# A change to a kernel

A Trainium2 kernel in raw Bass. Each change is traced through the code before it is run; then its result is given, and at the end why.

## The inputs

From the reference program:

~~~python
kernel_name = 'mk_macaron_d2_jaxref_r8_692c98'
~~~

The reference program's inputs, by name, type and shape:

~~~text
L0_attn_x: float32 [4, 1024, 128]
L0_attn_Wi: float32 [128, 128]
L0_attn_bi: float32 [128]
L0_attn_Wh: float32 [128, 128]
L0_attn_bh: float32 [128]
L0_ffn_w_up: float32 [512, 128]
L0_ffn_w_down: float32 [128, 512]
L1_attn_guidance_trajectories: float32 [64, 128]
L1_ffn_attn_mask: bool [512, 512]
L1_ffn_Wg: float32 [128, 16]
L1_ffn_Wq: float32 [16, 128, 64]
L1_ffn_bq: float32 [16, 64]
L1_ffn_Wkv: float32 [16, 128, 128]
L1_ffn_bkv: float32 [16, 128]
L1_ffn_Wo: float32 [16, 64, 128]
L1_ffn_bo: float32 [128]
L1_ffn_ln_g: float32 [128]
L1_ffn_ln_b: float32 [128]
~~~

## The kernel

This version passes the check below. Parts that the changes do not touch are left out, as marked.

~~~python
import math
from contextlib import ExitStack
import concourse.bass as bass
from concourse import mybir
fp32 = mybir.dt.float32
fp16 = mybir.dt.float16
bf16 = mybir.dt.bfloat16
ALU = mybir.AluOpType
ACT = mybir.ActivationFunctionType
P = 128
BATCH = 4
TIME = 1024
D = 128
FF = 512
BLOCKS = FF // P
STEPS = P // BATCH
TILES = TIME * BATCH // P
# ... lines 18 to 21 left out
MAG_EPS = 1e-6
# ... lines 23 to 25 left out
LO = 2048.0
def build(nc, x, wup_t, wdown_t, wi_t, wh_t, b_i, b_h, guides, ln_g, ln_b, ident32, ident16, diag_mask,
          window_mats, window_eps, out):
    ctx = ExitStack()
    with ctx:
        def sb(name, shape, dt=fp32):
            return ctx.enter_context(nc.sbuf_tensor(name, shape, dt))
        def bank(name, dt=fp32):
# ... lines 34 to 38 left out
        down_w = sb("down_w", [P, BLOCKS * D], fp16)
        wh_parts = sb("wh_parts", [P, 3, P], bf16)
        wh_low = sb("wh_low", [P, P], fp16)
        wi_parts = sb("wi_parts", [P, 3, P], bf16)
# ... lines 43 to 46 left out
        id32 = sb("id32", [P, P])
        id16 = sb("id16", [P, P], fp16)
# ... lines 49 to 59 left out
        w32 = sb("w32", [P, 2, FF])
        wtmp = sb("wtmp", [P, 2, FF])
        absum = sb("absum", [P, 2])
        warm = sb("warm", [P, 1])
        thr = sb("thr", [P, 4])
        rw32 = sb("rw32", [P, 2, P])
        rtmp = sb("rtmp", [P, 2, P])
# ... lines 67 to 76 left out
        guess = [sb(f"guess{i}", [P, P], fp16) for i in range(2)]
        h_lo = [sb(f"h_lo{i}", [P, P], fp16) for i in range(2)]
        h_near = [sb(f"h_near{i}", [P, P], fp16) for i in range(2)]
        xi16 = sb("xi16", [P, P], fp16)
        F = {}
        for s in ("pre", "post"):
            F[s] = dict(
                bn=sb(s + "_bn", [P, 6]), mv=sb(s + "_mv", [P, 3]), sd=sb(s + "_sd", [P, 2]),
# ... lines 85 to 87 left out
                g_parts=sb(s + "_g_parts", [P, BLOCKS, 2, P], fp16), junk=sb(s + "_junk", [P, 2 * P]),
                ss=sb(s + "_ss", [P, 1]), rms=sb(s + "_rms", [P, 1]), rden=sb(s + "_rden", [P, 1]),
                rs=sb(s + "_rs", [P, 1]))
        ln_bn, ln_mv, ln_r = sb("ln_bn", [P, 6]), sb("ln_mv", [P, 3]), sb("ln_r", [P, 1])
        xn = sb("xn", [P, D])
        xn_hi, xn_lo = sb("xn_hi", [P, P], fp16), sb("xn_lo", [P, P], fp16)
        x1 = [sb(f"x1_{i}", [P, D]) for i in range(2)]
        x2 = [sb(f"x2_{i}", [P, D]) for i in range(2)]
# ... lines 96 to 98 left out
        N1 = dict(bn=sb("n1_bn", [P, 6]), mv=sb("n1_mv", [P, 3]), r=sb("n1_r", [P, 1]), t=sb("n1_t", [P, D]),
                  xb=sb("n1_xb", [P, D]))
        N2 = dict(bn=sb("n2_bn", [P, 6]), mv=sb("n2_mv", [P, 3]), r=sb("n2_r", [P, 1]), t=sb("n2_t", [P, D]),
                  xb=sb("n2_xb", [P, D]))
        e_bn, e_mv, e_r = sb("e_bn", [P, 6]), sb("e_mv", [P, 3]), sb("e_r", [P, 1])
# ... lines 104 to 109 stand in the diff
        unit = sb("unit", [P, D])
        u_hi, u_lo = sb("u_hi", [P, P], fp16), sb("u_lo", [P, P], fp16)
        th, omt, rec, ex = (sb(n, [P, P]) for n in ("th", "omt", "rec", "ex"))
        ex_hi, ex_lo = sb("ex_hi", [P, P], fp16), sb("ex_lo", [P, P], fp16)
# ... lines 114 to 117 left out
        Z = [bank("Z0"), bank("Z1")]
        HF = bank("HF")
        U = [bank("U0"), bank("U1")]
        ZP = bank("ZP")
        DN = bank("DN")
        TA = bank("TA")
        down_bank = {"pre": DN, "post": U[0]}
        T, A, T_pre = TA[:, 0:P], TA[:, 2 * P:2 * P + D + 1], DN[:, 0:P]
        S = {}
# ... lines 127 to 130 left out
        for n in ("lnbn", "lnmv", "lnve", "lnr", "xn", "xnT", "xnhi", "xnlo", "hT", "x2",
                  "n1bn", "n1mv", "n1ve", "n1r", "n1t", "n1xb", "x4", "ebn", "emv", "eve", "er", "emb",
                  "shift", "diff", "mag2", "mag", "magc", "irec", "imag", "mw", "c1", "unit", "unitT",
                  "uhi", "ulo", "dots", "th", "omt", "rec0", "rec1", "ex", "exhi", "exlo", "infl", "rsum", "c2",
                  "vn", "v", "vhi", "vlo", "win", "wden", "wrec", "wscale", "x5", "n2bn", "n2mv", "n2ve", "n2r",
# ... lines 136 to 142 stand in the diff
        near_ready, zp_ready, guess_ready = S["near"], S["zp"], S["guess"]
        block = ctx.enter_context(nc.Block())
        def after(eng, name, n):
            if isinstance(n, int) and n <= 0:
                return
            eng.wait_ge(S[name], n)
        def tile_of(t):
            return X[:, bass.ds(t * D, D)]
        def stages(r, only=None):
# ... lines 152 to 156 left out
        def after_recurrence():
# ... lines 158 to 160 left out
            for k in range(STEPS):
                placed.append((k, TILES, "last", k))
                placed.append((behind_first(k), TILES, "traj", k))
                placed.append((43 + k, TILES + 1, "last", k))
                placed.append((k + (31 if k <= 10 else 29), TILES + 1, "traj", k))
                placed.append((60 + k, TILES + 2, "last", k))
# ... lines 167 to 172 stand in the diff
            return min(r + 2, TILES) if isinstance(r, int) else r + 2
        @block.sync
        def _(sp):
            def moves(r, par, k, only=None):
# ... lines 177 to 183 stand in the diff
                        sp.dma_start(emb_before[0:BATCH, :], emb[par][0:BATCH, :]).then_inc(S["shift"], 16)
                if k == 12 and traj and r - 1 < TILES:
                    after(sp, "diff", n_b)
                    sp.dma_start(emb_before[0:BATCH, :], emb[par][P - BATCH:P, :]).then_inc(S["shift"], 16)
                if k == 10 and last:
                    after(sp, "x6", n_c)
                    sp.sem_inc(S["passed_sp"], 1)
                    sp.dma_start(out[bass.ds(row, P), :], X[:, bass.ds(col, D)]).then_inc(S["stored"], 16)
            sp.dma_start(X[:, 0:D], x[0:P, :]).then_inc(S["in_x0"], 16)
            sp.dma_start(w32[:, 0, :], wup_t).then_inc(S["in_up"], 16)
            sp.dma_start(id32[:], ident32).then_inc(S["in_id"], 16)
            sp.dma_start(w32[:, 1, :].rearrange("p (b d) -> p b d", b=BLOCKS),
                         wdown_t.rearrange("(b p) d -> p b d", p=P)).then_inc(S["in_down"], 16)
            sp.dma_start(rw32[:, 0, :], wi_t).then_inc(S["in_r"], 16)
            sp.dma_start(rw32[:, 1, :], wh_t).then_inc(S["in_r"], 16)
# ... lines 199 to 201 left out
            for c in range(4):
# ... lines 203 to 205 left out
                if c == 0:
                    sp.dma_start(id16[:], ident16).then_inc(S["in_i16"], 16)
# ... lines 208 to 223 left out
        def _(pool):
# ... lines 225 to 230 left out
            def bias_parts():
# ... lines 232 to 236 left out
                nc.gpsimd.tensor_tensor(brest[:], bsum[:], bpart[:, 0, :], ALU.subtract).then_inc(S["bsplit"], 1)
# ... lines 238 to 240 left out
                nc.gpsimd.tensor_tensor(bpart[:, 2, :], brest[:], bpart[:, 1, :], ALU.subtract).then_inc(S["bsplit"], 1)
                pool.wait_ge(S["in_id"], 16)
                pool.wait_ge(S["bsplit"], 5)
                for row in range(3):
                    nc.gpsimd.tensor_tensor(bpart[:, row, :], bpart[:, row, :],
                                            id32[:, row:row + 1].to_broadcast([P, P]),
                                            ALU.mult).then_inc(S["bsplit"], 1)
                pool.wait_ge(S["bsplit"], 7)
                nc.gpsimd.tensor_tensor(bias_rows[:], bpart[:, 0, :], bpart[:, 1, :], ALU.add).then_inc(S["bsplit"], 1)
                pool.wait_ge(S["bsplit"], 9)
                nc.gpsimd.tensor_tensor(bias_rows[:], bias_rows[:], bpart[:, 2, :], ALU.add).then_inc(S["biased"], 1)
            def g_low(s, n, half):
                f = F[s]
                after(pool, s + f"g{half}", n)
                b = slice(2 * half, 2 * half + 2)
                nc.gpsimd.tensor_tensor(
                    f["g_parts"][:, b, 1, :], f["g"][:, half * 256:half * 256 + 256].rearrange("p (b c) -> p b c", b=2),
                    f["g_parts"][:, b, 0, :], ALU.subtract).then_inc(S[s + f"glo{half}"], 1)
            def root(dst, src, exponent, need, made, n):
                after(pool, need, n)
                nc.gpsimd.tensor_tensor(dst, src, exponent, ALU.pow).then_inc(S[made], 1)
# ... lines 262 to 268 stand in the diff
                if k == 3 and first:
                    root(F["post"]["sd"][:], F["post"]["mv"][:, 1:3], p_half[:], "postve", "postsd", n_a)
                if k == 4 and traj:
                    root(e_r[:], e_mv[:, 2:3], p_mhalf[:], "eve", "er", n_b)
                if k == 5 and last:
                    after(pool, "x5", n_c)
# ... lines 275 to 304 stand in the diff
                    if r == 1:
                        after(pool, "lnready", 2)
                    after(pool, "posty", n_a)
                    nc.gpsimd.tensor_tensor(N1["xb"][:], x3[:], half_b[:], ALU.add).then_inc(S["n1xb"], 1)
# ... lines 309 to 314 left out
                iteration(r, r % 2)
            for r, stage, k in after_recurrence():
                fill(r, r % 2, k, stage)
        @block.scalar
# ... lines 319 to 334 stand in the diff
            def gelu_high(s, n, half):
                after(act, s + f"up{half}", n)
                nc.scalar.activation(F[s]["g_parts"][:, 2 * half:2 * half + 2, 0, :],
                                     U[half][:, 0:256].rearrange("p (b c) -> p b c", b=2), ACT.Gelu)
            def gelu_full(s, n, half):
                nc.scalar.activation(F[s]["g"][:, half * 256:half * 256 + 256], U[half][:, 0:256],
                                     ACT.Gelu).then_inc(S[s + f"g{half}"], 1)
# ... lines 342 to 347 stand in the diff
                    gelu_high("pre", n_pre, 0)
                if k == 8 and first:
                    high(F["post"]["a_hi"][:], T, "postxsT", "posta_hi", n_a)
                if k == 9 and pre:
                    gelu_full("pre", n_pre, 0)
                if k == 10 and pre:
                    gelu_high("pre", n_pre, 1)
                if k == 11 and pre:
# ... lines 356 to 362 stand in the diff
                    gelu_full("post", n_a, 0)
                if k == 15 and traj:
                    after(act, "mag", n_b)
                    nc.scalar.activation(mw[:], mag[:], ACT.Tanh, scale=2.0).then_inc(S["mw"], 1)
# ... lines 367 to 372 left out
                if k == 20 and traj:
                    after(act, "dots", n_b)
                    nc.scalar.activation(th[:], A[:, 0:P], ACT.Tanh).then_inc(S["th"], 1)
# ... lines 376 to 387 left out
            act.wait_ge(S["ones"], 1)
# ... lines 389 to 395 left out
        def _(dve):
            def step(r, par, k):
                cols = slice(BATCH * k, BATCH * k + BATCH)
# ... lines 399 to 401 left out
            def stats(dst, src, made):
                nc.vector.bn_stats(dst, src).then_inc(S[made], 1)
            def aggr(dst, src, need, made, n):
                after(dve, need, n)
                nc.vector.bn_aggr(dst, src).then_inc(S[made], 1)
            def add_eps(mv, need, made, n):
                after(dve, need, n)
                nc.vector.tensor_scalar(mv[:, 2:3], mv[:, 1:2], LN_EPS, None, ALU.add).then_inc(S[made], 1)
            def double_norm_eps(mv, need, made, n):
                after(dve, need, n)
                nc.vector.tensor_scalar(mv[:, 2:3], mv[:, 1:2], 1.0 + LN_EPS, LN_EPS * LN_EPS,
                                        ALU.mult, ALU.add).then_inc(S[made], 1)
            def normalise(dst, src, mv, scale, need, made, n):
                after(dve, need, n)
                nc.vector.tensor_scalar(dst, src, mv[:, 0:1], scale, ALU.subtract, ALU.mult).then_inc(S[made], 1)
            def gained(dst, src, mv, need, made, n):
                after(dve, need, n)
                nc.vector.scalar_tensor_tensor(dst, src, mv[:, 0:1], half_g[:], ALU.subtract,
                                               ALU.mult).then_inc(S[made], 1)
            def low(dst, src, hi, need, made, n):
                after(dve, need, n)
                nc.vector.tensor_tensor(dst, src, hi, ALU.subtract).then_inc(S[made], 1)
            def ffn_den(s, n):
                f = F[s]
                after(dve, s + "sd", n)
                nc.vector.scalar_tensor_tensor(f["den"][:], f["sd"][:, 1:2], RMS_EPS, f["sd"][:, 0:1],
                                               ALU.mult, ALU.add).then_inc(S[s + "den"], 1)
            def ffn_scale(s, n):
# ... lines 430 to 435 stand in the diff
                nc.vector.scalar_tensor_tensor(f["junk"][:], down_bank[s][:, P:3 * P], 1.0, dmask[:], ALU.mult, ALU.mult,
                                               accum_out=f["ss"][:]).then_inc(S[s + "ss"], 1)
            def out_den(s, n):
                f = F[s]
                after(dve, s + "rms", n)
                nc.vector.tensor_scalar(f["rden"][:], f["rms"][:], 2.0 / math.sqrt(FF), 2.0 * RMS_EPS,
                                        ALU.mult, ALU.add).then_inc(S[s + "rden"], 1)
            def out_scale(s, n):
                f = F[s]
                after(dve, s + "rden", n)
                nc.vector.reciprocal(f["rs"][:], f["rden"][:]).then_inc(S[s + "rs"], 1)
            def ffn_out(s, n, dst, res):
                f = F[s]
                after(dve, s + "rs", n)
                nc.vector.scalar_tensor_tensor(dst, down_bank[s][:, 0:P], f["rs"][:], res, ALU.mult,
                                               ALU.add).then_inc(S[s + "y"], 1)
            def fill(r, par, k, only=None):
                pre, first, traj, last = stages(r, only)
                n_pre, n_a, n_b, n_c = r + 2, r, r - 1, r - 2
                fp, fa = F["pre"], F["post"]
                pa, pb, pc = 1 - par, par, 1 - par
                prepared = r + 2 < TILES
                if r < 0:
                    if k == 0:
                        stats(fp["bn"][:], tile_of(0), "prebn")
                    if k == 1:
                        aggr(fp["mv"][:, 0:2], fp["bn"][:], "prebn", "premv", 1)
                        add_eps(fp["mv"], "premv", "preve", 1)
                    if k == 3:
                        ffn_den("pre", 1)
                        ffn_scale("pre", 1)
                    if k == 4:
# ... lines 468 to 483 stand in the diff
                    nc.vector.scalar_tensor_tensor(x4[pb][:], N1["t"][:], N1["r"][:], N1["xb"][:], ALU.mult,
# ... lines 485 to 493 stand in the diff
                    if traj:
                        after(dve, "x4", n_b)
                        stats(e_bn[:], x4[pb][:], "ebn")
                    if first:
                        add_eps(fa["mv"], "postmv", "postve", n_a)
                if k == 3:
# ... lines 500 to 506 left out
                    if last:
                        after(dve, "wden", n_c)
                        nc.vector.reciprocal(wrec[:], wden[:]).then_inc(S["wrec"], 1)
                    if traj:
                        add_eps(e_mv, "emv", "eve", n_b)
                    if last:
                        after(dve, "wrec", n_c)
                        nc.vector.tensor_tensor(wscale[:], wrec[:], gscale[:], ALU.mult).then_inc(S["wscale"], 1)
                if k == 4:
                    if pre and r >= 0:
                        low(fp["a_lo"][:], T_pre, fp["a_hi"][:], "prea_hi", "prea_lo", n_pre)
                    if last:
                        after(dve, "wscale", n_c)
                        nc.vector.scalar_tensor_tensor(x5[:], A[:, 0:D], wscale[:], x4[pc][:], ALU.mult,
                                                       ALU.add).then_inc(S["x5"], 1)
                if k == 5:
                    if first:
                        ffn_den("post", n_a)
                    if traj:
                        normalise(emb[pb][:], x4[pb][:], e_mv, e_r[:], "er", "emb", n_b)
                    if first:
# ... lines 528 to 534 stand in the diff
                if k == 7:
                    if last:
                        aggr(N2["mv"][:, 0:2], N2["bn"][:], "n2bn", "n2mv", n_c)
                    if prepared and r >= 0:
                        stats(fp["bn"][:], tile_of(r + 2), "prebn")
                    if last:
                        double_norm_eps(N2["mv"], "n2mv", "n2ve", n_c)
# ... lines 542 to 546 left out
                if k == 9:
                    if first:
                        low(fa["a_lo"][:], T, fa["a_hi"][:], "posta_hi", "posta_lo", n_a)
                    if last:
                        after(dve, "n2t", n_c)
                        after(dve, "n2r", n_c)
                        nc.vector.scalar_tensor_tensor(tile_of(r - 3), N2["t"][:], N2["r"][:], N2["xb"][:], ALU.mult,
# ... lines 554 to 585 stand in the diff
                    low(u_lo[:], unit_bank(r), u_hi[:], "uhi", "ulo", n_b)
                if k == 19 and pre:
                    out_den("pre", n_pre)
                    out_scale("pre", n_pre)
                if k == 20:
                    if pre:
                        ffn_out("pre", n_pre, x1[1 - par][:], tile_of(r + 1))
                    if traj:
                        after(dve, "th", n_b)
                        nc.vector.tensor_scalar(omt[:], th[:], -1.0, 1.0, ALU.mult, ALU.add).then_inc(S["omt"], 1)
                if k == 21 and pre:
# ... lines 597 to 604 stand in the diff
                    after(dve, "vn" if half else "omt", n_b)
                    nc.vector.reciprocal(rec[:, c], omt[:, c]).then_inc(S[f"rec{half}"], 1)
                if k == 23 and pre:
                    normalise(xn[:], x1[1 - par][:], ln_mv, ln_r[:], "lnr", "xn", n_pre)
                if k == 25 and first:
                    sum_squares("post", n_a)
                if k == 26:
                    if pre:
                        low(xn_lo[:], T, xn_hi[:], "xnhi", "xnlo", n_pre)
                    if traj:
                        after(dve, "rec1", n_b)
                        nc.vector.scalar_tensor_tensor(ex[:], th[:], 1.0, rec[:], ALU.add,
                                                       ALU.mult).then_inc(S["ex"], 1)
# ... lines 618 to 623 left out
                if k == 28:
                    if first:
                        ffn_out("post", n_a, x3[:], x2[pa][:])
                    if pre:
                        after(dve, "xi", n_pre)
                        nc.vector.tensor_scalar(xi16[:], Z[1 - par][:, 0:P], HALF_MAX, -HALF_MAX, ALU.min,
                                                ALU.max).then_inc(S["xi16"], 1)
# ... lines 631 to 649 left out
                        double_norm_eps(N1["mv"], "n1mv", "n1ve", n_a)
                if k == 31:
# ... lines 652 to 655 left out
                    if traj:
                        after(dve, "vhi", n_b)
                        nc.vector.scalar_tensor_tensor(v_lo[pb][:], v_hi[pb][:], -LO, v[:], ALU.mult,
                                                       ALU.add).then_inc(S["vlo"], 1)
# ... lines 660 to 668 left out
            def sum_weights(loaded, i):
                dve.wait_ge(S[loaded], 16)
                nc.vector.tensor_reduce(absum[:, i:i + 1], w32[:, i, :], mybir.AxisListType.X, ALU.add,
                                        apply_absolute_value=True).then_inc(S["abs"], 1)
            def ternary_weights(w, i):
                dve.wait_ge(S["thr_sum"], i + 1)
                for sign in (0, 1):
                    nc.vector.tensor_scalar(thr[:, 2 * sign + i:2 * sign + i + 1], (A, HF)[i][:, 0:1],
                                            (0.5 - sign) / (FF * D), None, ALU.mult).then_inc(S["thr"], 1)
                dve.wait_ge(S["thr"], 2 * i + 2)
                nc.vector.tensor_scalar(wtmp[:, i, :], w32[:, i, :], thr[:, 2 + i:3 + i], None,
                                        ALU.is_lt).then_inc(S["below"], 1)
# ... lines 681 to 687 stand in the diff
                nc.vector.tensor_scalar(wh_low[:], rw32[:, 1, :], HALF_MAX, -HALF_MAX, ALU.min,
# ... lines 689 to 704 stand in the diff
                if k == 3:
# ... lines 706 to 717 stand in the diff
                if k == 0:
                    dve.wait_ge(S["in_x"], 48)
                    dve.wait_ge(S["in_c"], 32)
                if k == 10:
                    dve.wait_ge(S["in_g"], 16)
                    dve.wait_ge(S["pads"], 2)
                    nc.vector.tensor_tensor(gwork[:], g32[:], g32[:], ALU.mult).then_inc(S["gprep"], 1)
                if k == 11:
                    dve.wait_ge(S["gprep"], 1)
                    nc.vector.reduce_sum(gsm[:, 0:1], gwork[:], mybir.AxisListType.X).then_inc(S["gprep"], 1)
                if k == 12:
                    nc.vector.reduce_max(gsm[:, 1:2], gwork[:], mybir.AxisListType.X).then_inc(S["gprep"], 1)
                if k == 13:
                    dve.wait_ge(S["in_ln"], 32)
                    nc.vector.tensor_scalar(half_g[:], half_g[:], 0.5, None, ALU.mult).then_inc(S["lnready"], 1)
                    nc.vector.tensor_scalar(half_b[:], half_b[:], 0.5, None, ALU.mult).then_inc(S["lnready"], 1)
                if k == 14:
                    dve.wait_ge(S["gpe"], 1)
                    nc.vector.reduce_max(gone[0:1, 0:1], A[0:1, 0:GUIDES], mybir.AxisListType.X).then_inc(S["gprep"], 1)
                if k == 15:
                    dve.wait_ge(S["gprep"], 4)
                    nc.vector.tensor_scalar(gone[0:1, 1:2], gone[0:1, 0:1], 1.0, None, ALU.max).then_inc(S["gprep"], 1)
                if k == 18:
                    dve.wait_ge(S["gpe"], 2)
                    nc.vector.tensor_copy(gmax2[:], A[:, 64:65]).then_inc(S["gprep"], 1)
                if k == 22:
                    dve.wait_ge(S["gps"], 2)
                    nc.vector.reciprocal(igscale[:], gscale[:]).then_inc(S["gprep"], 1)
                    nc.vector.tensor_scalar(gsm[:, 3:4], gsm[:, 2:3], RMS_EPS, None, ALU.max).then_inc(S["gprep"], 1)
# ... lines 747 to 753 left out
                    nc.vector.tensor_scalar(gwork[:], g32[:], gsm[:, 4:5], None, ALU.mult).then_inc(S["gprep"], 1)
                    nc.vector.tensor_copy(guide_val[0:GUIDES, 0, 0:D], gval[:]).then_inc(S["gprep"], 1)
# ... lines 756 to 763 left out
                    nc.vector.tensor_copy(guide_hat[:, 0, 0:GUIDES], A[:, 0:GUIDES]).then_inc(S["gprep"], 1)
# ... lines 765 to 775 left out
        def _(pe):
            def mm(dst, stationary, moving, start, stop):
                return nc.tensor.matmul(dst, stationary, moving, start=start, stop=stop, skip_group_check=True)
# ... lines 779 to 793 left out
            def ahead_step(r, par, k):
                cols = slice(BATCH * k, BATCH * k + BATCH)
                side, last = before(par, k)
# ... lines 797 to 801 left out
            def low_step(r, par, k):
                cols = slice(BATCH * k, BATCH * k + BATCH)
                side, last = before(par, k)
# ... lines 805 to 807 left out
                pe.wait_ge(hlo_ready, r * STEPS + k)
                loaded(Z[par][:, cols], wh_low[:], h_lo[side][:, last], False, True).then_inc(z_ready, 1)
            def up(s, n, i):
                b, part = i // 2, i % 2
# ... lines 812 to 816 left out
                last = mm(U[b // 2][:, (b % 2) * P:(b % 2) * P + P], up_w[:, b * P:b * P + P], a[:], part == 0,
                          part == 1)
                if i in (3, 7):
                    last.then_inc(S[s + f"up{i // 4}"], 1)
            def down(s, n, i):
                b, part = i // 2, i % 2
                if i in (0, 4):
                    after(pe, s + f"glo{i // 4}", n)
                mm(down_bank[s][:, 0:P], F[s]["g_parts"][:, b, part, :], down_w[:, b * D:b * D + D], i == 0, i == 7)
            def gram(s, b):
                g = F[s]["g_parts"]
                last = mm(down_bank[s][:, P:3 * P], g[:, b, 0, :], g[:, b, :, :].rearrange("p a c -> p (a c)"),
# ... lines 829 to 834 stand in the diff
            def biases(par):
                mm(Z[1 - par][:, 0:P], bias_rows[:], ones16[:], True, False)
            def first_biases(i):
                mm(Z[i][:, 0:P], bias[:], ones32[0:1, :], True, False)
            def input_product(n, par, i):
# ... lines 840 to 843 left out
                last = mm(Z[1 - par][:, 0:P], w, a, False, False)
                if i == 4:
                    last.then_inc(S["xi"], 1)
            def fill(r, par, k, only=None):
                pre, first, traj, last = stages(r, only)
# ... lines 849 to 856 stand in the diff
                    whole = r == 3
                    mm(A, wmats[:, 4 if whole else 0, :], v_hi[pc][:], True, False)
                    done = mm(A, wmats[:, 5 if whole else 1, :], v_lo[pc][:], False, whole)
# ... lines 860 to 863 left out
                if k == 2 and pre:
                    if r == -1:
                        pe.wait_ge(S["in_id"], 16)
                    if r == 1:
                        pe.wait_ge(S["gprep"], 17)
# ... lines 869 to 874 left out
                if k in (5, 6) and pre:
                    if r == -1 and k == 5:
                        pe.wait_ge(S["tern"], 1)
                    for i in range(4):
                        up("pre", r + 2, 4 * (k - 5) + i)
                if k == 7 and first:
                    transpose(F["post"]["xs"][:], "postxs", r, "postxsT", T)
                if k == 10 and first:
                    if r == TILES:
# ... lines 884 to 904 stand in the diff
                    after(pe, "ulo", r - 1)
# ... lines 906 to 919 stand in the diff
                    if r == 0:
# ... lines 921 to 926 stand in the diff
                    input_product(r + 2, par, 4)
                if k == 28 and traj:
                    after(pe, "exlo", r - 1)
# ... lines 930 to 941 stand in the diff
                if r == 0 and k == 16:
                    pe.wait_ge(S["gprep"], 5)
                    mm(A[:, 64:65], ones32[0:1, :], gone[0:1, 1:2], True, True).then_inc(S["gpe"], 1)
                if r == 0 and k == 27:
                    pe.wait_ge(S["gprep"], 11)
                    pe.wait_ge(S["xnlo"], 2)
                    nc.tensor.transpose(A[:, 0:GUIDES], gwork[:], id32[0:GUIDES, 0:GUIDES]).then_inc(S["gpe"], 1)
            def turn(r, par, k):
                opening = r == 0 and k == 0
                if opening:
                    pe.wait_ge(S["in_i16"], 16)
                    input_copy(r, k).then_inc(zp_ready, 1)
# ... lines 954 to 967 left out
def window_constants():
# ... lines 969 to 971 left out
    for to in range(STEPS):
# ... lines 973 to 980 left out
        unit = 10 * max(w - 1, 1)
# ... lines 982 to 1022 left out
~~~

## The check

Each version is built for the chip and then run in the instruction-level simulator with its race detector on. The run must end, and the outputs must be finite and agree with the reference within bounds. A version can fail by a data race, a semaphore race, a deadlock, NaN or inf, wrong values, a read of memory that it has not written, or a refusal by the build. The simulator fills memory that was never written with NaN and refuses most reads of bytes that still belong to an earlier tile. The race detector takes semaphore waits and drains, with what follows from them, as order. Queue order serves between TensorE's matmuls and transposes, except in the row-tile case below; on another engine it does not order a compute instruction's write after an earlier compute instruction's read, whatever the distance. It also counts as data races, when nothing orders them, two engines on one PSUM bank and 32-partition quadrant, reads included; two matmuls from different row tiles of one tiling mode into one bank and quadrant; and two Pool instructions in which different Q7 cores both read or both write the same 16 partitions, the cores being counted from each operand's start partition. A wait on an engine's compute instruction covers its earlier compute instructions. Most reads of SBUF or PSUM bytes last written under another tensor's name are refused, padding included.

## Change 1, to the kernel above

~~~diff
--- before.py
+++ after.py
@@ -104,6 +104,7 @@
         emb = [sb(f"emb{i}", [P, D]) for i in range(2)]
         emb_before = sb("emb_before", [P, D])
         diff = sb("diff", [P, D])
+        minus_four, minus_before = sb("minus_four", [P, P]), sb("minus_before", [P, P])
         sq_junk = sb("sq_junk", [P, D])
         mag2, mag, magc, irec, imag = (sb(n, [P, 1]) for n in ("mag2", "mag", "magc", "irec", "imag"))
         mw, c1, c2, rsum = (sb(n, [P, 1]) for n in ("mw", "c1", "c2", "rsum"))
@@ -136,7 +137,7 @@
                   "n2t", "n2xb", "x6",
                   "z", "h", "near", "zp", "guess", "hlo", "xi", "xi16", "stored",
                   "in_x0", "in_x1", "in_x", "in_up", "in_down", "in_id", "in_mask", "in_r", "in_b1", "in_b", "in_g", "in_i16", "in_c", "in_ln",
-                  "split", "abs", "thr_sum", "thr", "tern", "below", "gprep", "gps", "gpe", "ones",
+                  "split", "abs", "abs_down", "vgate", "steps", "shifts", "ghi", "glo", "wcol", "thr_sum", "thr", "tern", "below", "gprep", "gps", "gpe", "ones",
                   "pconst", "bsplit", "biased", "ones16", "lnready", "pads", "passed_sp"):
             S[n] = sem(n)
         z_ready, h_ready, hlo_ready = S["z"], S["h"], S["hlo"]
@@ -167,6 +168,10 @@
             rank = {(TILES, "first"): 0, (TILES, "last"): 1, (TILES, "traj"): 2, (TILES + 1, "last"): 3,
                     (TILES + 1, "traj"): 4, (TILES + 2, "last"): 5}
             return [(r, stage, k) for _, r, stage, k in sorted(placed, key=lambda e: (e[0], rank[e[1], e[2]]))]
+        def mixed(r):
+            return DN[:, 0:P] if r == TILES else x2[1 - r % 2][:]
+        def step_of(r):
+            return U[1][:, 0:P] if r == TILES + 1 else diff[:]
         def unit_bank(r):
             return DN[:, 0:P] if r == TILES + 1 else T
         def pre_count(r):
@@ -177,7 +182,7 @@
                 _, _, traj, last = stages(r, only)
                 n_b, n_c = r - 1, r - 2
                 row, col = (r - 3) * P, (r - 3) * D
-                if k == 6 and traj:
+                if k == 6 and traj and r <= TILES:
                     after(sp, "emb", n_b)
                     sp.dma_start(emb_before[BATCH:P, :], emb[par][0:P - BATCH, :]).then_inc(S["shift"], 16)
                     if r == 2:
@@ -262,7 +267,7 @@
             def fill(r, par, k, only=None):
                 pre, first, traj, last = stages(r, only)
                 n_pre, n_a, n_b, n_c = r + 2, r, r - 1, r - 2
-                if k == (23 if r < 0 else 10) and r + 2 < TILES:
+                if k == (19 if r < 0 else 10) and r + 2 < TILES:
                     root(F["pre"]["sd"][:], F["pre"]["mv"][:, 1:3], p_half[:], "preve", "presd", r + 3)
                 if k == 1 and r < 0:
                     root(F["pre"]["sd"][:], F["pre"]["mv"][:, 1:3], p_half[:], "preve", "presd", n_pre)
@@ -275,30 +280,38 @@
                     nc.gpsimd.tensor_tensor(N2["xb"][:], x5[:], half_b[:], ALU.add).then_inc(S["n2xb"], 1)
                 if k == 7 and last:
                     root(N2["r"][:], N2["mv"][:, 2:3], p_mhalf[:], "n2ve", "n2r", n_c)
-                if k == 9 and pre:
+                if k == 9 and pre and r >= 0:
                     g_low("pre", n_pre, 0)
-                if k == 11 and pre:
+                if k == 11 and pre and r >= 0:
                     g_low("pre", n_pre, 1)
                 if k == 13 and traj:
                     root(mag[:], mag2[:], p_half[:, 0:1], "mag2", "mag", n_b)
-                if k == 14 and first:
+                if k == 14 and first and r < TILES:
                     g_low("post", n_a, 0)
                 if k == 16 and r == 0:
                     root(gsm[:, 2:3], gsm[:, 0:1], p_half[0:GUIDES, 0:1], "gprep", "gps", 2)
                 if k == 16 and traj:
-                    after(pool, "unit", n_b)
+                    after(pool, "c1", n_b)
                     nc.gpsimd.tensor_tensor(vn[:], unit[:], c1[:].to_broadcast([P, D]), ALU.mult).then_inc(S["vn"], 1)
                 if k == 17:
                     if pre:
                         root(F["pre"]["rms"][:], F["pre"]["ss"][:], p_half[:, 0:1], "press", "prerms", n_pre)
                 if k == 18 and r == 0:
                     root(gscale[:], gmax2[:], p_half[:, 0:1], "gprep", "gps", 6)
-                if k == 18 and first:
+                if k == 18 and first and r < TILES:
                     g_low("post", n_a, 1)
                 if k == 22 and pre:
                     root(ln_r[:], ln_mv[:, 2:3], p_mhalf[:], "lnve", "lnr", n_pre)
                 if k == 22 and r == 0:
                     bias_parts()
+                if k == 20 and r == 2:
+                    nc.gpsimd.tensor_scalar(minus_before[:, 0:BATCH], id32[:, P - BATCH:P], -1.0, None,
+                                            ALU.mult).then_inc(S["steps"], 1)
+                    nc.gpsimd.memset(minus_before[:, BATCH:P], 0.0).then_inc(S["steps"], 1)
+                    nc.gpsimd.tensor_scalar(minus_four[:, 0:BATCH], id32[:, 0:BATCH], 1.0, None,
+                                            ALU.mult).then_inc(S["steps"], 1)
+                    nc.gpsimd.tensor_tensor(minus_four[:, BATCH:P], id32[:, BATCH:P], id32[:, 0:P - BATCH],
+                                            ALU.subtract).then_inc(S["shifts"], 1)
                 if k == 25 and first:
                     root(F["post"]["rms"][:], F["post"]["ss"][:], p_half[:, 0:1], "postss", "postrms", n_a)
                 if k == 29 and first:
@@ -319,16 +332,19 @@
         def _(act):
             def step(r, par, k):
                 cols = slice(BATCH * k, BATCH * k + BATCH)
-                if r == 0 and k == 0:
-                    act.wait_ge(S["xi"], 1)
-                else:
+                if not (r == 0 and k == 0):
                     act.wait_ge(z_ready, r * STEPS + k)
                 nc.scalar.activation(HF[:, cols], Z[par][:, cols], ACT.Tanh).then_inc(h_ready, 1)
                 nc.scalar.activation(h_near[par][:, cols], Z[par][:, cols], ACT.Tanh).then_inc(near_ready, 1)
             def foresee(r, par, k):
                 cols = slice(BATCH * k, BATCH * k + BATCH)
-                act.wait_ge(zp_ready, r * STEPS + (k + 1))
-                nc.scalar.activation(guess[par][:, cols], ZP[:, cols], ACT.Tanh).then_inc(guess_ready, 1)
+                first = r == 0 and k == 0
+                if first:
+                    act.wait_ge(S["xi"], 1)
+                else:
+                    act.wait_ge(zp_ready, r * STEPS + (k + 1))
+                nc.scalar.activation(guess[par][:, cols], (Z[par] if first else ZP)[:, cols],
+                                     ACT.Tanh).then_inc(guess_ready, 1)
             def high(dst, src, need, made, n, scale=1.0):
                 after(act, need, n)
                 nc.scalar.activation(dst, src, ACT.Copy, scale=scale).then_inc(S[made], 1)
@@ -342,6 +358,10 @@
             def fill(r, par, k, only=None):
                 pre, first, traj, last = stages(r, only)
                 n_pre, n_a, n_b, n_c = r + 2, r, r - 1, r - 2
+                if k == 2 and r == -1:
+                    act.wait_ge(S["in_down"], 16)
+                    nc.scalar.activation(wtmp[:, 1, :], w32[:, 1, :], ACT.Abs,
+                                         accum_out=absum[:, 1:2]).then_inc(S["abs_down"], 1)
                 if k == 3 and pre:
                     high(F["pre"]["a_hi"][:], T_pre, "prexsT", "prea_hi", n_pre)
                 if k == 7 and pre:
@@ -356,7 +376,7 @@
                     gelu_full("pre", n_pre, 1)
                 if k == 12 and traj:
                     after(act, "diff", n_b)
-                    nc.scalar.activation(sq_junk[:], diff[:], ACT.Square, accum_out=mag2[:]).then_inc(S["mag2"], 1)
+                    nc.scalar.activation(sq_junk[:], step_of(r), ACT.Square, accum_out=mag2[:]).then_inc(S["mag2"], 1)
                 if k == 13 and first:
                     gelu_high("post", n_a, 0)
                 if k == 14 and first:
@@ -430,6 +450,13 @@
                 f = F[s]
                 after(dve, s + "den", n)
                 nc.vector.reciprocal(f["scale"][:], f["den"][:]).then_inc(S[s + "scale"], 1)
+            def g_low(s, n, half):
+                f = F[s]
+                after(dve, s + f"g{half}", n)
+                b = slice(2 * half, 2 * half + 2)
+                nc.vector.tensor_tensor(
+                    f["g_parts"][:, b, 1, :], f["g"][:, half * 256:half * 256 + 256].rearrange("p (b c) -> p b c", b=2),
+                    f["g_parts"][:, b, 0, :], ALU.subtract).then_inc(S[s + f"glo{half}"], 1)
             def sum_squares(s, n):
                 f = F[s]
                 after(dve, s + "gram", n)
@@ -468,16 +495,24 @@
                         normalise(fp["xs"][:], tile_of(0), fp["mv"], fp["scale"][:], "prescale", "prexs", 1)
                     if k == 6:
                         low(fp["a_lo"][:], T_pre, fp["a_hi"][:], "prea_hi", "prea_lo", 1)
+                    if k == 9:
+                        g_low("pre", 1, 0)
+                    if k == 10:
+                        split_high()
+                        g_low("pre", 1, 1)
+                        split_rest(0)
                     if k == 18:
                         dve.wait_ge(S["in_x1"], 16)
-                if k == 18 and r < 0:
-                    stats(fp["bn"][:], tile_of(r + 2), "prebn")
-                    aggr(fp["mv"][:, 0:2], fp["bn"][:], "prebn", "premv", r + 3)
-                    add_eps(fp["mv"], "premv", "preve", r + 3)
-                if k == 29 and r < 0:
-                    ffn_den("pre", r + 3)
-                    ffn_scale("pre", r + 3)
-                    normalise(fp["xs"][:], tile_of(r + 2), fp["mv"], fp["scale"][:], "prescale", "prexs", r + 3)
+                        stats(fp["bn"][:], tile_of(1), "prebn")
+                        split_rest(1)
+                        aggr(fp["mv"][:, 0:2], fp["bn"][:], "prebn", "premv", 2)
+                        split_rest(2)
+                        add_eps(fp["mv"], "premv", "preve", 2)
+                if k == 22 and r < 0:
+                    add_eps(ln_mv, "lnmv", "lnve", 1)
+                    ffn_den("pre", 2)
+                    ffn_scale("pre", 2)
+                    normalise(fp["xs"][:], tile_of(1), fp["mv"], fp["scale"][:], "prescale", "prexs", 2)
                 if k == 0 and traj:
                     after(dve, "n1t", n_b)
                     after(dve, "n1r", n_b)
@@ -485,9 +520,10 @@
                                                    ALU.add).then_inc(S["x4"], 1)
                 if k == 1 and first:
                     after(dve, "hT", n_a)
-                    nc.vector.tensor_tensor(x2[pa][:], DN[:, 0:P], x1[pa][:], ALU.add).then_inc(S["x2"], 1)
-                    after(dve, "x2", n_a)
-                    stats(fa["bn"][:], x2[pa][:], "postbn")
+                    if r < TILES:
+                        nc.vector.tensor_tensor(x2[pa][:], DN[:, 0:P], x1[pa][:], ALU.add).then_inc(S["x2"], 1)
+                        after(dve, "x2", n_a)
+                    stats(fa["bn"][:], mixed(r), "postbn")
                 if k == 2:
                     if first:
                         aggr(fa["mv"][:, 0:2], fa["bn"][:], "postbn", "postmv", n_a)
@@ -528,7 +564,7 @@
                         ffn_scale("post", n_a)
                 if k == 6:
                     if first:
-                        normalise(fa["xs"][:], x2[pa][:], fa["mv"], fa["scale"][:], "postscale", "postxs", n_a)
+                        normalise(fa["xs"][:], mixed(r), fa["mv"], fa["scale"][:], "postscale", "postxs", n_a)
                     if last:
                         after(dve, "x5", n_c)
                         stats(N2["bn"][:], x5[:], "n2bn")
@@ -554,32 +590,32 @@
                                                        ALU.add).then_inc(S["x6"], 1)
                 if k == 10 and prepared and r >= 0:
                     add_eps(fp["mv"], "premv", "preve", r + 3)
-                if k == 11 and traj:
+                if k == 11 and traj and r <= TILES:
                     after(dve, "shift", 32 * n_b)
                     nc.vector.tensor_tensor(diff[:], emb[pb][:], emb_before[:], ALU.subtract).then_inc(S["diff"], 1)
-                if k == 13 and prepared and r >= 0:
+                if k == 12 and prepared and r >= 0:
                     ffn_den("pre", r + 3)
                     ffn_scale("pre", r + 3)
-                if k == 14:
-                    if traj:
-                        after(dve, "mag", n_b)
-                        nc.vector.tensor_scalar(magc[:], mag[:], MAG_EPS, None, ALU.max).then_inc(S["magc"], 1)
-                    if prepared and r >= 0:
-                        normalise(fp["xs"][:], tile_of(r + 2), fp["mv"], fp["scale"][:], "prescale", "prexs", r + 3)
-                    if traj:
-                        after(dve, "magc", n_b)
-                        nc.vector.reciprocal(irec[:], magc[:]).then_inc(S["irec"], 1)
+                if k == 13 and prepared and r >= 0:
+                    normalise(fp["xs"][:], tile_of(r + 2), fp["mv"], fp["scale"][:], "prescale", "prexs", r + 3)
+                if k in (14, 18) and first and r == TILES:
+                    g_low("post", n_a, k // 18)
+                if k == 14 and traj:
+                    after(dve, "mag", n_b)
+                    nc.vector.tensor_scalar(magc[:], mag[:], MAG_EPS, None, ALU.max).then_inc(S["magc"], 1)
+                    after(dve, "magc", n_b)
+                    nc.vector.reciprocal(irec[:], magc[:]).then_inc(S["irec"], 1)
+                    after(dve, "irec", n_b)
+                    nc.vector.tensor_scalar(imag[:], mag[:], MAG_EPS, irec[:], ALU.is_gt,
+                                            ALU.mult).then_inc(S["imag"], 1)
                 if k == 15 and traj:
-                    after(dve, "irec", n_b)
-                    nc.vector.scalar_tensor_tensor(imag[:], mag[:], MAG_EPS, irec[:], ALU.is_gt,
-                                                   ALU.mult).then_inc(S["imag"], 1)
+                    after(dve, "imag", n_b)
+                    nc.vector.tensor_scalar(unit[:], step_of(r), imag[:], None, ALU.mult).then_inc(S["unit"], 1)
+                if k == 16 and traj:
                     after(dve, "mw", n_b)
                     nc.vector.tensor_scalar(c1[:], mw[:], igscale[:], (1.0 - GUIDE) * LO, ALU.mult,
                                             ALU.mult).then_inc(S["c1"], 1)
-                    after(dve, "imag", n_b)
-                    nc.vector.tensor_scalar(unit[:], diff[:], imag[:], None, ALU.mult).then_inc(S["unit"], 1)
-                if k == 16 and traj:
-                    nc.vector.tensor_scalar(v[:, D:D + 1], mw[:], LO, None, ALU.mult)
+                    nc.vector.tensor_scalar(v[:, D:D + 1], mw[:], LO, None, ALU.mult).then_inc(S["vgate"], 1)
                 if k == 17 and pre:
                     sum_squares("pre", n_pre)
                 if k == 18 and traj:
@@ -597,8 +633,10 @@
                     after(dve, "prey", n_pre)
                     stats(ln_bn[:], x1[1 - par][:], "lnbn")
                     aggr(ln_mv[:, 0:2], ln_bn[:], "lnbn", "lnmv", n_pre)
-                if k == 22 and pre:
+                if k == 22 and pre and r >= 0:
                     add_eps(ln_mv, "lnmv", "lnve", n_pre)
+                if k == 13 and first and r == TILES:
+                    nc.vector.tensor_copy(x2[pa][:], DN[:, 0:P]).then_inc(S["x2"], 1)
                 if k in (22, 24) and traj:
                     half = (k - 22) // 2
                     c = slice(half * P // 2, (half + 1) * P // 2)
@@ -681,7 +719,7 @@
                 dve.wait_ge(S["below"], i + 1)
                 nc.vector.scalar_tensor_tensor(w[:], w32[:, i, :], thr[:, i:i + 1], wtmp[:, i, :], ALU.is_gt,
                                                ALU.subtract).then_inc(S["tern"], 1)
-            def recurrent_weights():
+            def split_high():
                 dve.wait_ge(S["in_b1"], 32)
                 nc.vector.tensor_tensor(bias[:], rbias1[0:1, 0, :], rbias1[0:1, 1, :], ALU.add).then_inc(S["tern"], 1)
                 dve.wait_ge(S["in_r"], 32)
@@ -689,16 +727,17 @@
                                         ALU.max).then_inc(S["tern"], 1)
                 for i, w in enumerate((wi_parts, wh_parts)):
                     nc.vector.tensor_copy(w[:, 0, :], rw32[:, i, :]).then_inc(S["split"], 1)
+            def split_rest(part):
                 for i, w in enumerate((wi_parts, wh_parts)):
-                    dve.wait_ge(S["split"], 1 + i)
-                    nc.vector.tensor_tensor(rtmp[:, i, :], rw32[:, i, :], w[:, 0, :],
-                                            ALU.subtract).then_inc(S["split"], 1)
-                for i, w in enumerate((wi_parts, wh_parts)):
-                    dve.wait_ge(S["split"], 3 + i)
-                    nc.vector.tensor_copy(w[:, 1, :], rtmp[:, i, :]).then_inc(S["split"], 1)
-                for i, w in enumerate((wi_parts, wh_parts)):
-                    dve.wait_ge(S["split"], 5 + i)
-                    nc.vector.tensor_tensor(w[:, 2, :], rtmp[:, i, :], w[:, 1, :], ALU.subtract).then_inc(S["tern"], 1)
+                    dve.wait_ge(S["split"], 2 * part + 1 + i)
+                    if part == 0:
+                        nc.vector.tensor_tensor(rtmp[:, i, :], rw32[:, i, :], w[:, 0, :],
+                                                ALU.subtract).then_inc(S["split"], 1)
+                    if part == 1:
+                        nc.vector.tensor_copy(w[:, 1, :], rtmp[:, i, :]).then_inc(S["split"], 1)
+                    if part == 2:
+                        nc.vector.tensor_tensor(w[:, 2, :], rtmp[:, i, :], w[:, 1, :],
+                                                ALU.subtract).then_inc(S["tern"], 1)
             def first_tile(k):
                 if k == 0:
                     dve.wait_ge(S["in_x0"], 16)
@@ -706,12 +745,8 @@
                     sum_weights("in_up", 0)
                 if k == 5:
                     ternary_weights(up_w, 0)
-                if k == 7:
-                    sum_weights("in_down", 1)
                 if k == 8:
                     ternary_weights(down_w, 1)
-                if k == 9:
-                    recurrent_weights()
                 if k == 16:
                     dve.wait_ge(S["in_mask"], 16)
             def prepare_guides(k):
@@ -829,6 +864,19 @@
                           b == 0, b == BLOCKS - 1)
                 if b == BLOCKS - 1:
                     last.then_inc(S[s + "gram"], 1)
+            def down_and_gram(s, n):
+                g, d = F[s]["g_parts"], down_bank[s]
+                for b in range(BLOCKS):
+                    if b in (0, 2):
+                        after(pe, s + f"g{b // 2}", n)
+                    mm(d[:, 0:P], g[:, b, 0, :], down_w[:, b * D:b * D + D], b == 0, False)
+                    mm(d[:, P:2 * P], g[:, b, 0, :], g[:, b, 0, :], False, False)
+                for b in range(BLOCKS):
+                    if b in (0, 2):
+                        after(pe, s + f"glo{b // 2}", n)
+                    mm(d[:, 0:P], g[:, b, 1, :], down_w[:, b * D:b * D + D], False, False)
+                    last = mm(d[:, 2 * P:3 * P], g[:, b, 0, :], g[:, b, 1, :], False, b == BLOCKS - 1)
+                last.then_inc(S[s + "gram"], 1)
             def transpose(src, need, n, made, dst):
                 after(pe, need, n)
                 nc.tensor.transpose(dst, src, id32[:]).then_inc(S[made], 1)
@@ -849,8 +897,10 @@
                 pa, pb, pc = 1 - par, par, 1 - par
                 if k == 0 and first:
                     if r == TILES:
+                        after(pe, "prey", r)
+                        mm(DN[:, 0:P], id32[:], x1[pa][:], True, False)
                         after(pe, "hlo", r * STEPS)
-                    mm(DN[:, 0:P], guess[pa][:], id16[:], True, False)
+                    mm(DN[:, 0:P], guess[pa][:], id16[:], r < TILES, False)
                     mm(DN[:, 0:P], h_lo[pa][:], id16[:], False, True).then_inc(S["hT"], 1)
                 if k == 1 and last:
                     after(pe, "vlo", r - 2)
@@ -884,21 +934,32 @@
                         after(pe, "preg0", r)
                     for i in range(4):
                         up("post", r, i)
-                if k == 11 and pre:
+                if r == -1 and k == 11:
+                    pe.wait_ge(S["tern"], 2)
+                    down_and_gram("pre", 1)
+                if k == 11 and pre and r >= 0:
                     for i in range(4):
                         down("pre", r + 2, i)
                 if k == 12 and first:
                     for i in range(4, 8):
                         up("post", r, i)
-                if k == 13 and pre:
+                if k == 13 and pre and r >= 0:
                     for i in range(4, 8):
                         down("pre", r + 2, i)
-                if k in (14, 15) and pre:
+                if k in (14, 15) and pre and r >= 0:
                     gram("pre", 2 * k - 28)
                     gram("pre", 2 * k - 27)
+                if k == 7 and r == TILES + 1 and traj:
+                    after(pe, "shifts", 1)
+                    mm(U[1][:, 0:P], minus_before[:], emb[1 - par][:], True, False)
+                if k == 8 and r == TILES + 1 and traj:
+                    after(pe, "emb", r - 1)
+                    mm(U[1][:, 0:P], minus_four[:], emb[par][:], False, True).then_inc(S["diff"], 1)
                 if k == 16 and traj:
                     transpose(unit[:], "unit", r - 1, "unitT", unit_bank(r))
-                if k == 17 and first:
+                if k == 17 and first and r == TILES:
+                    down_and_gram("post", r)
+                if k == 17 and first and r < TILES:
                     for i in range(4):
                         down("post", r, i)
                 if k == 19 and traj:
@@ -906,14 +967,14 @@
                     mm(A[:, 0:P], guide_hat[:, 0, :], u_hi[:], True, False)
                     mm(A[:, 0:P], guide_hat[:, 1, :], u_hi[:], False, False)
                     mm(A[:, 0:P], guide_hat[:, 0, :], u_lo[:], False, True).then_inc(S["dots"], 1)
-                if k == 20 and first:
+                if k == 20 and first and r < TILES:
                     for i in range(4, 8):
                         down("post", r, i)
-                if k in (21, 22) and first:
+                if k in (21, 22) and first and r < TILES:
                     gram("post", 2 * k - 42)
                     gram("post", 2 * k - 41)
                 if r == -1 and k == 19:
-                    pe.wait_ge(S["tern"], 6)
+                    pe.wait_ge(S["tern"], 3)
                     first_biases(0)
                     first_biases(1)
                 if k == 24 and pre:
@@ -921,6 +982,8 @@
                         pe.wait_ge(S["gprep"], 6)
                     transpose(xn[:], "xn", r + 2, "xnT", T)
                 if k == 26 and pre:
+                    if r == -1:
+                        pe.wait_ge(S["tern"], 6)
                     for i in range(4):
                         input_product(r + 2, par, i)
                 if k == 27 and pre:
@@ -930,12 +993,10 @@
                     mm(A, ex_hi[:], guide_val[:, 0, :], True, False)
                     mm(A, ex_hi[:], guide_val[:, 1, :], False, False)
                     mm(A, ex_lo[:], guide_val[:, 0, :], False, True).then_inc(S["infl"], 1)
-                if r == -1 and k in (1, 7):
-                    i = k // 7
-                    pe.wait_ge(S["abs"], i + 1)
+                if r == -1 and k in (1, 3):
+                    i = k // 3
+                    pe.wait_ge(S["abs_down" if i else "abs"], 1)
                     mm((A, HF)[i][:, 0:1], ones32[:], absum[:, i:i + 1], True, True).then_inc(S["thr_sum"], 1)
-                if r == -1 and k == 9:
-                    pe.wait_ge(S["tern"], 2)
                 if r == 0 and k == 13:
                     pe.wait_ge(S["gprep"], 3)
                     nc.tensor.transpose(A[0:1, 0:GUIDES], gsm[:, 1:2], id32[0:GUIDES, 0:GUIDES]).then_inc(S["gpe"], 1)
~~~

### Trace

1. The diff, hunk by hunk:
 - New SBUF tensors `minus_four` and `minus_before`. New semaphores, of which `abs_down`, `vgate`, `steps` and `shifts` are used.
 - `mixed(r)` and `step_of(r)` pick DN or U[1] in place of x2 and diff on the tail rounds. SP skips the k=6 shift at r=TILES+1.
 - Pool: the r<0 root moves to k=19, `g_low` is narrowed, `vn` waits on `c1`, and the shift matrices are built at r=2, k=20.
 - ACT: `step(0,0)` loses its `xi` wait. `foresee(0,0)` waits on `xi` and reads Z[0] instead of ZP. An Abs sum of w32[:,1] fills absum[:,1:2].
 - DVE: its own `g_low`, `split_high`/`split_rest`, x2 copied from DN at r=TILES, regrouped unit/imag/c1, tile-1 scale and normalise at k=22 instead of k=29.
 - PE: `down_and_gram`, x1 added into DN at r=TILES, two fp32 shift matmuls into U[1], `tern` waits 2, 3 and 6, and the second threshold sum at k=3.

2. Shift matrices. Column j≥4 of `minus_four` is I[:,j]−I[:,j−4], and columns 0..3 are I. As stationary operand this gives emb[j]−emb[j−4]. `minus_before` columns 0..3 are −I[:,124+j], which gives −emb_prev[124+j]. The remaining columns are memset to zero, so every byte is written. PE waits `shifts`≥1. That increment sits on the fourth Pool instruction, and a wait covers the engine's earlier ones. The values match the old `diff`.

3. U[1] at r=TILES+1. Does the new matmul overwrite U[1] while ACT still reads the last gelu? `down_and_gram("post", r)` makes PE wait `postg1`, whose `gelu_full` follows `gelu_high` on ACT. ACT's Square waits `diff`. DVE's `unit` reaches U[1] through `imag`, `mag` and `mag2`, hence after ACT's read. `diff` counts 1..TILES−1 come from DVE and the last from PE. That last one follows PE's wait on `emb`=TILES, which DVE posts after its final diff. The increments are ordered.

4. Shift DMAs. SP still issues the k=12 copy at r=TILES (r−1=31<32). It reads emb[0] and writes `emb_before`, and no printed line touches `emb_before` afterwards. emb[1] is rewritten at r=33 after DVE's r=32 wait, 32·31=992. The first traj round posts 48 and each later one up to r=TILES 32, so 992 includes the r=31 reads of emb[1]. That closes.

5. `tern` counts: up_w 1, down_w 2, bias 3, wh_low 4, then 5 and 6 from `split_rest(2)`. PE's waits are 1 before up_w, 2 before down_w, 3 before `first_biases`, and 6 before `input_product`. `split_rest(part)` waits 2·part+1+i: 1,2, then 3,4, then 5,6 against six increments. Consistent.

6. Abs sum. ACT writes wtmp[:,1,:] as by-product. DVE rewrites it after `thr_sum`≥2, which follows `abs_down`. There is no cycle: ACT's k=2 waits only on a DMA.

7. `down_and_gram`. The first matmul starts the bank, clearing its bits over 2 KiB; as the Trainium skill's PSUM page states, later groups without the start flag overwrite where bits are clear and add where set. Regions 0:P, P:2P and 2P:3P are disjoint columns, so the sums are right. `pre` `glo` 1 comes from DVE and 2 from Pool. PE's round-0 up matmuls come after its wait for 1, so these increments are ordered too.

8. DN at r=TILES holds x1 plus guess plus h_lo with one start. `postbn` and `postxs` read it on DVE. The copy to x2 at k=13 precedes `ffn_out`, which waits `postrs`, a later DVE increment that covers the copy. PE reuses DN only after `unit`.

9. `imag` as tensor_scalar with an immediate and a [P,1] pointer is of the same form as `c1`. `vn` waiting on `c1` covers `unit`, earlier on DVE.

10. `foresee(0,0)`. Before: `act.wait_ge(zp_ready, 1)` then a read of ZP. The increment for 1 is PE's `input_copy(r, k).then_inc(zp_ready, 1)`. Its body is left out, but by its name and the shapes it copies from `xi16`. After: `act.wait_ge(S["xi"], 1)`, then a read of `Z[par]` = Z[0], columns 0:4.

11. Who else uses bank Z[0] then? DVE fill, k=28, unchanged: `after(dve, "xi", n_pre)` then `nc.vector.tensor_scalar(xi16[:], Z[1 - par][:, 0:P], ...)`. At r=−1, n_pre=1 and par=−1%2=1, so it reads Z[0] across all partitions, after `xi`≥1. ACT and DVE are therefore released by the very same increment, the fifth input-product matmul.

12. Does anything order those two reads? `xi16` marks DVE's completion. The old `zp_ready` wait would have carried it to ACT through PE. The new ACT wait skips it, and `step(0,0)` now has no wait at all. Its dropped `xi` wait suggests that foresee comes first on ACT. With the old order foresee-then-step, the `zp_ready` wait held ACT's step read of Z[0] behind DVE's as well. No other printed ACT wait ahead of the opening read names `xi16` or a DVE increment after it; ACT's lines 367–372, 376–387 and 389–395 are left out.

13. Does it matter that both are reads? The PSUM page puts ScalarE-read with VectorE-read on one bank and quadrant among the collisions, even at the same bytes, and the check counts it. All four quadrants are shared.

14. Could ZP or Z writes by PE make it worse? `loaded(Z[par]...)` for step 1 is reached after `hlo`, which needs ACT's step. The earlier `ahead_step` lines are left out. They are not needed for the finding.

15. Weighing: counts, values and the tail rounds hold on the printed lines, and no cycle was found. The Z[0] read by ACT at the opening has lost its order against DVE's `xi16` clamp, on every schedule, at the start of the recurrence. The likely result is a reported PSUM bank conflict, a data race. The remaining doubt is an unseen ACT wait.

Verdict before the run: it fails with a data race (chance of passing: 14 in 100).

### Result

The version failed with a data race.

~~~text
PsumBankConflict: PSUM bank conflict (core 0): Activation READ(Z0) and the earlier DVE READ(Z0) both use PSUM bank 0, partitions 0-31, and nothing orders them: the earlier instruction is DVE instruction #45 and engine Activation is only synchronized with DVE instructions through #44.
Prior Instruction I-7519 : DVE TensorScalarPtr wait:S[xi]>=1 out=[dt.float16@xi16_set:[[128, 128], [1, 128]]] in=[dt.float32@Z0_set:[[512, 128], [1, 128]], 65504, -65504] op0=AluOpType.min reverse0=False op1=AluOpType.max reverse1=False apply_transpose=False is_tensor_scalar_addr=False is_scalar_tensor_tensor=False is_tensor_tensor_scan=False negate_second_output=False  update:S[xi16]++1
Current Instruction I-1364 : ACT Activation wait:S[xi]>=1 out=[dt.float16@guess0_set:[[128, 128], [1, 4]]] in=[dt.float32@Z0_set:[[512, 128], [1, 4]], 0, 1, 0] func=ActivationFunctionType.Tanh  update:S[guess]++1
~~~

## Trying a fix

Steps 10 to 13 found this fault: DVE instruction #45 is the `xi16` clamp, reading `Z0` at r=-1, k=28, and the `guess0` Tanh in `foresee(0,0)` knows DVE only through #44. Waiting for `xi16` instead of `xi` supplies the order and keeps the direct read.

~~~diff
--- before.py
+++ after.py
@@ -341,5 +341,5 @@
                 first = r == 0 and k == 0
                 if first:
-                    act.wait_ge(S["xi"], 1)
+                    act.wait_ge(S["xi16"], 1)
                 else:
                     act.wait_ge(zp_ready, r * STEPS + (k + 1))
~~~

The clamp posts `xi16` on completion and itself waited for `xi`, so the new wait orders ACT after both DVE's read and PE's writes; ACT's later `step(0,0)` inherits it. No count changes, and the clamp needs no guess, so no cycle appears. The first error came at the opening, so the tail rounds with `U[1]` and `DN` have not been run yet; a fault hidden there is the main risk. Chance of passing: 77 in 100.

The patched version failed with a semaphore race.

~~~text
SemaphoreRace: The program ends on core 0 but no engine of the core is ordered after these semaphore increments. Wait for each on core 0 before the program ends (a plain Pool drain also waits for Pool's own DMAs):
  semaphore $166 shift: SP (I-287) (incremented it to 1008)
~~~

### A second try, on top of the first

The first fault is gone; a second one, which it hid, now shows. The message names `shift`, raised to 1008 by SP. Before DVE's difference at r=2 two copies post 32; each later round adds its k=12 and k=6 copies, so `32 * n_b` is exact, and at r=TILES=32 the last wait is for 992. The k=12 copy of that same round still passes `r - 1 < TILES` (31<32) and posts 16 more: 1008. It used to feed round TILES+1, where the change's `r <= TILES` on DVE's difference removed the only wait for it, while the change narrowed only SP's k=6 copy. Step 4 noted that the copy has no reader but missed its unwaited completion. The repair has to drop this dead copy; a wait for 1008 would only keep useless work.

~~~diff
--- before.py
+++ after.py
@@ -188,5 +188,5 @@
                     if r == 2:
                         sp.dma_start(emb_before[0:BATCH, :], emb[par][0:BATCH, :]).then_inc(S["shift"], 16)
-                if k == 12 and traj and r - 1 < TILES:
+                if k == 12 and traj and r < TILES:
                     after(sp, "diff", n_b)
                     sp.dma_start(emb_before[0:BATCH, :], emb[par][P - BATCH:P, :]).then_inc(S["shift"], 16)
~~~

The k=12 copy now last runs at r=31, so `shift` ends at 992, which DVE awaits at r=32. That wait also covers the reads of `emb[1]` before its rewrite at r=33. SP loses only its wait for `diff`=31, needed by that copy alone. The message lists no other increment, and the first try's run had reached the program's end check; the values in the tail are the remaining risk. Chance of passing: 88 in 100.

The patched version passed the check.

The run confirms both hunks together: the race detector and the values pass, though the patched version was not run on a chip. The first hunk alone had cleared the bank conflict; the second was not tested alone. The patch cures both faults. The first try's remark that `step(0,0)` inherits the wait rests on left-out lines, the order of `foresee` before `step` on ACT; the passing run agrees with it. In the second try's count, the 32 that come before each later difference are the k=12 copy of the round before and the k=6 copy of its own round. It gives up the overlap of the opening Tanh with the clamp and the idle copy at r=TILES; the change otherwise stays.

## Why change 1 failed

The rule comes from the first message and the PSUM page: ScalarE and VectorE may not use one bank and 32-partition quadrant at once, reads included. Before the change the opening `foresee` read ZP after `zp_ready`, posted by `input_copy`, whose unprinted body likely consumes `xi16`; if so, the order ran DVE, PE, ACT.

The second message gives another rule: some engine has to be ordered after each DMA's completion increment before the program ends. Before the change DVE's wait `32 * n_b` at r=TILES+1 asked for 1024, which covered the k=12 copy of r=TILES.

A chip can be harmed by the first fault: the PSUM page measured ScalarE-read against VectorE-read on one bank and quadrant as raising the collision error, mostly with wrong data, when the accesses overlap. One increment freed both here, so overlap is likely (not run).

The trace in hindsight. Steps 10 to 13 decided the first fault: they set ACT's `xi` wait beside the clamp's and found both on Z0.

Step 4 held the second fault without seeing it. It found the copy at r=TILES unread, but closed on 992 without asking who waits for that copy's own increment. Step 15 is therefore false where it says that the counts and the tail rounds hold.

Recounted: `shift` reaches 48 + 29·32 + 16 = 992 at the r=32 wait, `tern` reaches 6, the split waits run 1 to 6, and `diff` gets 31 increments from DVE and one from PE.

Steps 10 and 12 rested on unprinted lines: the body of `input_copy`, and the order of `foresee` before `step` on ACT. The first result settles the doubt in step 15: no unseen ACT wait orders the two reads.

To carry over. When a change moves a read to another PSUM bank and swaps its wait, list every other engine's access to that bank and quadrant, and see that the new wait still leaves each ordered. A read on VectorE beside a read on ScalarE of the same bank and quadrant needs an order that follows the first reader's own completion, as the PSUM page's collision rule covers two reads. When a change removes the only wait that covered a DMA's completion increment, drop that DMA if nothing needs its data, or wait for it elsewhere.
